# A change to a kernel

A Trainium2 kernel in raw Bass. Each change is traced through the code before it is run; then its result is given, and at the end why.

## The inputs

From the reference program:

~~~python
kernel_name = 'mk_dlrm_tower_d1_rec_r8_e8b203'
~~~

The reference program's inputs, by name, type and shape:

~~~text
dense_ctx: float32 [512, 16]
ids: int32 [512, 48]
tbl_0: float32 [1250, 32]
tbl_1: float32 [125000, 32]
tbl_2: float32 [125000, 32]
tbl_3: float32 [1000, 32]
tbl_4: float32 [125000, 32]
tbl_5: float32 [1000, 32]
tbl_6: float32 [12500, 32]
tbl_7: float32 [1000, 32]
tbl_8: float32 [1250, 32]
tbl_9: float32 [12500, 32]
tbl_10: float32 [1250, 32]
tbl_11: float32 [125000, 32]
tbl_12: float32 [1250, 32]
tbl_13: float32 [1000, 32]
tbl_14: float32 [12500, 32]
tbl_15: float32 [1000, 32]
tbl_16: float32 [1250, 32]
tbl_17: float32 [1000, 32]
tbl_18: float32 [1250, 32]
tbl_19: float32 [1250, 32]
tbl_20: float32 [1250, 32]
tbl_21: float32 [1000, 32]
tbl_22: float32 [12500, 32]
tbl_23: float32 [125000, 32]
tbl_24: float32 [1000, 32]
tbl_25: float32 [12500, 32]
tbl_26: float32 [1000, 32]
tbl_27: float32 [125000, 32]
tbl_28: float32 [1000, 32]
tbl_29: float32 [1000, 32]
tbl_30: float32 [1250, 32]
tbl_31: float32 [12500, 32]
tbl_32: float32 [12500, 32]
tbl_33: float32 [12500, 32]
tbl_34: float32 [1250, 32]
tbl_35: float32 [12500, 32]
tbl_36: float32 [12500, 32]
tbl_37: float32 [1000, 32]
tbl_38: float32 [1250, 32]
tbl_39: float32 [12500, 32]
tbl_40: float32 [1250, 32]
tbl_41: float32 [1250, 32]
tbl_42: float32 [1250, 32]
tbl_43: float32 [1000, 32]
tbl_44: float32 [1250, 32]
tbl_45: float32 [12500, 32]
tbl_46: float32 [12500, 32]
tbl_47: float32 [1250, 32]
W_top1: float32 [208, 512]
b_top1: float32 [512]
W_top2: float32 [512, 256]
b_top2: float32 [256]
W_top3: float32 [256, 1]
L0_rec_W0: float32 [2304, 128]
L0_rec_b0: float32 [128]
L0_rec_W1: float32 [3072, 128]
L0_rec_b1: float32 [128]
~~~

## The kernel

This version passes the check below.

~~~python
import numpy as np
from contextlib import ExitStack
import concourse.bass as bass
from concourse import mybir
F32 = mybir.dt.float32
F32R = mybir.dt.float32r
I32 = mybir.dt.int32
ALU = mybir.AluOpType
ACT = mybir.ActivationFunctionType
AX = mybir.AxisListType
B, F, K, C = 512, 48, 32, 128
HID = C // 2
DENSE = 16
N1, N2 = 512, 256
P = 128
NBLK = B // P
KT = 4
COLS = KT * P
TILES = B * K // COLS
U, V = 8, 16
NA = F // U
NBX, NBY = F // V, HID // V
MIX = NA
SHIFTS = U // 2 + 1
RIGHT = [("x", 1), ("x", 2), ("x", 0), ("x", "mix"), ("y", 0), ("y", 1), ("y", 2), ("y", 3)]
NG, NGX, NGY = len(RIGHT), NBX + 1, NBY
BANKS = 4
assert NGX % BANKS == 0 and NGY % BANKS == 0
PAIRS0 = [((0, 0), (0, 1)), ((0, 1), (2, 3)), ((1, 1), (0, 1)), ((1, 1), (2, 4)), ((2, 3), (0, MIX))]
PAIRS1 = [((NGX + b, NGX + b), (2 * i, 2 * i + 1)) for b in range(NBY) for i in range(NA // 2)]
PAIRS = PAIRS0 + PAIRS1
NP0, NP1, NP = len(PAIRS0), len(PAIRS1), len(PAIRS)
FIRST = [min(j for j in range(NP) if g in PAIRS[j][0]) for g in range(NG)]
LAST = [max(j for j in range(NP) if g in PAIRS[j][0]) for g in range(NG)]
KIND = "PDPNPDPNPDNNPDPNP"
assert len(KIND) == NP
SPLIT = [j for j in range(NP) if KIND[j] != "N"]
NATIVE = [j for j in range(NP) if KIND[j] == "N"]
RING = 6
SLOT = [j % RING for j in range(NP0)] + [j % RING for j in range(NP1)]
assert NP0 <= RING and NP1 % RING == 0
GATHERS_PER_STEP = 7
ROW_BLOCKS = 2
TPB = TILES // NBLK
LEFTS = 3
SP_LOOP_FROM = 5
LOOP_FROM = 5
assert LOOP_FROM % 2 == 1 and TILES % 2 == 0 and (TILES - SP_LOOP_FROM) % LEFTS == 0 and SP_LOOP_FROM >= LEFTS
PE_TRANSPOSE = 1
PE_MIX = 9
PE_RIGHT = [13, 14, 16, 16, 1, 4, 6, 10]
ACT_ROWS = 0
ACT_HIGH_X = 4
ACT_MIX = 10
ACT_RELU0 = 8
ACT_RELU1 = 3
DVE_LOW_Y = 12
DVE_LOW_X = 6
DVE_SUM1 = 4
DVE_SUM0 = 1
DVE_LATE = 2
PICK_RIGHT = {0: 0, 1: 1, 2: 2, 3: 3, "mix": 4}
PICK_MIX = 5
NPICK = 6
def pair_index(s, j):
    if isinstance(s, int):
        if s == 0:
            return j
        if s == TILES:
            return NP * s - NP1 + j - NP0
    return s * NP + (j - NP1)
def count(kinds, s, j):
    n0 = sum(1 for x in range(NP0) if KIND[x] in kinds)
    n1 = sum(1 for x in range(NP0, NP) if KIND[x] in kinds)
    here = sum(1 for x in range(j + 1) if KIND[x] in kinds)
    if isinstance(s, int):
        if s == 0:
            return here
        if s == TILES:
            here -= n0
    return s * (n0 + n1) + (here - n1)
def group_index(s, g):
    if isinstance(s, int):
        if s == 0:
            return g
        if s == TILES:
            return NG * s - NGY + g - NGX
    return s * NG + (g - NGY)
def before(s, j, here):
    at = s if isinstance(s, int) else LOOP_FROM
    x, y = at, j
    while x >= 0:
        y -= 1
        if y < 0:
            x, y = x - 1, NP - 1
        if x >= 0 and present(x, y) and here(y):
            return pair_index(s, j) - (pair_index(at, j) - pair_index(x, y) - 1)
    return None
def present(s, j):
    if isinstance(s, int):
        return 0 <= s <= TILES and not (s == 0 and j >= NP0) and not (s == TILES and j < NP0)
    return True
def steps(engine, step):
    for s in range(-1, LOOP_FROM):
        step(s, s // 2, s % 2)
    with engine.Fori(0, (TILES - 1 - LOOP_FROM) // 2) as i:
        step(i * 2 + LOOP_FROM, i + LOOP_FROM // 2, 1)
        step(i * 2 + LOOP_FROM + 1, i + LOOP_FROM // 2 + 1, 0)
    for s in (TILES - 1, TILES):
        step(s, s // 2, s % 2)
def has(s, lo, hi):
    return not isinstance(s, int) or lo <= s <= hi
def build(nc, ids, dense, tables, w0, b0, w1, b1, wt1, bt1, wt2, bt2, wt3, pick_c, mix_rows_c, factors_c, out):
    with ExitStack() as ctx:
        def sb(name, shape, dt):
            return ctx.enter_context(nc.sbuf_tensor(name, shape, dt))
        def pb(name, shape, dt):
            return ctx.enter_context(nc.psum_tensor(name, shape, dt))
        def sem(name):
            return ctx.enter_context(nc.semaphore(name))
        mix_rows = sb("mix_rows", [P, 2], I32)
        factors = sb("factors", [P, 2], F32)
        idx = sb("idx", [P, NBLK, F], I32)
        rows = sb("rows", [P, F, ROW_BLOCKS * K], F32)
        rows_t = sb("rows_t", [P, KT, P], F32)
        ident = sb("ident", [P, P], F32)
        pick = sb("pick", [P, NPICK, P], F32R)
        xs = sb("xs", [P, COLS], F32R)
        x_full = sb("x_full", [HID, COLS], F32)
        left = sb("left", [P, LEFTS * NA, COLS], F32)
        left_mix = sb("left_mix", [P, COLS], F32)
        y = sb("y", [P, 2, COLS], F32)
        ys = sb("ys", [P, 2, COLS], F32R)
        z = sb("z", [P, 2, COLS], F32)
        prod = sb("prod", [P, RING, 2, COLS], F32)
        prod_hi = sb("prod_hi", [P, RING, 2, COLS], F32R)
        prod_lo = sb("prod_lo", [P, RING, 2, COLS], F32R)
        w_full = sb("w_full", [P, max(1, len(NATIVE)), 2, C], F32)
        w_hi = sb("w_hi", [P, len(SPLIT), 2, C], F32R)
        w_lo = sb("w_lo", [P, len(SPLIT), 2, C], F32R)
        sums0 = sb("sums0", [P, TILES // 2, P], F32)
        sums1 = sb("sums1", [P, TILES // 2, P], F32)
        bias0 = sb("bias0", [P, 1], F32)
        bias1 = sb("bias1", [P, 1], F32)
        top1 = sb("top1", [P, 2, N1], F32)
        top2 = sb("top2", [P, N1 // P, N2], F32)
        top3 = sb("top3", [P, N2 // P], F32)
        tbias1 = sb("tbias1", [P, N1 // P], F32)
        tbias2 = sb("tbias2", [P, N2 // P], F32)
        dense_in = sb("dense_in", [P, NBLK, DENSE], F32)
        h_in = sb("h_in", [P, 2, B], F32)
        h1 = left[:, 0:N1 // P, :]
        h2 = left[:, NA:NA + N2 // P, :]
        y_out = z[0:1, 0, :]
        pick_f = sums1[:, 0:NPICK, :]
        w0_fg = prod[:, 0:3].rearrange("p r e c -> p (r e c)")[:, 0:NA * NBX * C] \
            .rearrange("p (a b c) -> p a b c", a=NA, b=NBX)
        w0_gf = prod[:, 3:6].rearrange("p r e c -> p (r e c)")[:, 0:NA * NBX * C] \
            .rearrange("p (a b c) -> p a b c", a=NA, b=NBX)
        w1_fh = left[:, 0:NA].rearrange("p a c -> p (a c)").rearrange("p (a b c) -> p a b c", a=NA, b=NBY)
        w0_mix = left[:, NA, 0:2 * C].rearrange("p (o c) -> p o c", o=2)
        def weight(j):
            found = []
            for g, a in zip(*PAIRS[j]):
                of, b = RIGHT[g]
                found.append(w0_mix[:, 0, :] if a == MIX else (w0_fg if of == "x" else w1_fh)[:, a, b, :])
            return found
        acc0 = pb("acc0", [P, COLS], F32)
        acc1 = pb("acc1", [P, COLS], F32)
        right = pb("right", [P, BANKS, COLS], F32)
        stage = pb("stage", [P, 2, COLS], F32)
        ids_in = sem("ids_in")
        gathered = [sem(f"gathered{m}") for m in range(NBLK)]
        x_stored = sem("x_stored")
        x_saved = sem("x_saved")
        left_in = sem("left_in")
        w0_in = sem("w0_in")
        w1_in = sem("w1_in")
        mix_in = sem("mix_in")
        mix_w_in = sem("mix_w_in")
        factors_in = sem("factors_in")
        pick_in = sem("pick_in")
        small_in = sem("small_in")
        dense_inn = sem("dense_inn")
        consts = sem("consts")
        picks = sem("picks")
        pad0 = sem("pad0")
        w_sum = sem("w_sum")
        w_his = sem("w_his")
        w_los = sem("w_los")
        dense_t = sem("dense_t")
        dense_c = sem("dense_c")
        zeroed = sem("zeroed")
        tile_in = sem("tile_in")
        rows_t_ready = sem("rows_t_ready")
        transposed = sem("transposed")
        x_hi = sem("x_hi")
        x_lo = sem("x_lo")
        mix_made = sem("mix_made")
        mix_ready = sem("mix_ready")
        right_ready = sem("right_ready")
        multiplied = sem("multiplied")
        hi_ready = sem("hi_ready")
        lo_by_dve = sem("lo_by_dve")
        lo_by_pool = sem("lo_by_pool")
        contracted = sem("contracted")
        y_ready = sem("y_ready")
        y_hi = sem("y_hi")
        y_lo = sem("y_lo")
        z_ready = sem("z_ready")
        summed0 = sem("summed0")
        summed1 = sem("summed1")
        h_ready = sem("h_ready")
        top_mm = sem("top_mm")
        top_act = sem("top_act")
        stored = sem("stored")
        block = ctx.enter_context(nc.Block())
        x_dram = nc.dram_tensor("x_dram", (LEFTS, F, COLS), F32, kind="Internal").ap()
        W0_DMAS = 2 * sum(2 * b + 1 for b in range(NBX))
        W1_DMAS = NA * NBY
        @block.sync
        def _(sp):
            sp.dma_start(idx[:], ids.rearrange("(m p) f -> p m f", p=P)).then_inc(ids_in, 16)
            sp.dma_start(mix_rows[:], mix_rows_c).then_inc(mix_in, 16)
            sp.dma_start(factors[:], factors_c).then_inc(factors_in, 16)
            sp.dma_start(pick_f, pick_c).then_inc(pick_in, 16)
            sp.dma_start(dense_in[:], dense.rearrange("(m p) d -> p m d", p=P)).then_inc(dense_inn, 16)
            for b in range(NBX):
                for a in range(2 * b + 1):
                    sp.dma_start(w0_fg[:, a, b, :], w0.rearrange("(a u b v) c -> a b v u c", a=NA, u=U, b=NBX)[a, b]) \
                        .then_inc(w0_in, 16)
                    sp.dma_start(w0_gf[:, a, b, :], w0.rearrange("(b v a u) c -> a b v u c", b=NBX, v=V, a=NA)[a, b]) \
                        .then_inc(w0_in, 16)
            sp.dma_start(bias0[:], b0.rearrange("(p o) -> p o", o=1)).then_inc(small_in, 16)
            sp.dma_start(bias1[:], b1.rearrange("(p o) -> p o", o=1)).then_inc(small_in, 16)
            sp.dma_start(tbias1[:], bt1.rearrange("(p n) -> p n", p=P)).then_inc(small_in, 16)
            sp.dma_start(tbias2[:], bt2.rearrange("(p n) -> p n", p=P)).then_inc(small_in, 16)
            sp.dma_start(top3[:], wt3.rearrange("(p n) o -> p (n o)", p=P)).then_inc(small_in, 16)
            sp.dma_start(top2[:], wt2.rearrange("(p n) c -> p n c", p=P)).then_inc(small_in, 16)
            sp.dma_start(top1[:, 1, :], wt1[HID:HID + P, :]).then_inc(small_in, 16)
            sp.wait_ge(zeroed, 1)
            sp.dma_start(top1[HID:P, 0, :], wt1[0:HID, :]).then_inc(small_in, 16)
            sp.dma_start(top1[0:DENSE, 0, :], wt1[HID + P:HID + P + DENSE, :]).then_inc(small_in, 16)
            def save_and_copy(tile, slot, first=False):
                sp.wait_ge(x_stored, tile(1, 1))
                sp.dma_start(x_dram[slot], x_full[0:F, :]).then_inc(x_saved, 16)
                sp.wait_ge(x_saved, tile(16, 16))
                if first:
                    sp.wait_ge(left_in, 16 * NA)
                for a in range(NA):
                    sp.dma_start(left[:, slot * NA + a, :],
                                 x_dram[slot, U * a:U * (a + 1), :].unsqueeze(0).broadcast_to([V, U, COLS])) \
                        .then_inc(left_in, 16)
            for t in range(SP_LOOP_FROM):
                save_and_copy(lambda a, b, t=t: a * t + b, t % LEFTS, t == 1)
            with sp.Fori(0, (TILES - SP_LOOP_FROM) // LEFTS) as i:
                for n in range(LEFTS):
                    save_and_copy(lambda a, b, n=n: i * (a * LEFTS) + (a * (SP_LOOP_FROM + n) + b),
                                  (SP_LOOP_FROM + n) % LEFTS)
            sp.wait_ge(top_act, 3)
            sp.dma_start(out.rearrange("b o -> o b"), y_out).then_inc(stored, 16)
            sp.wait_ge(stored, 16)
        @block.gpsimd
        def _(pool):
            def gather(m, f):
                nc.gpsimd.indirect_dma_start(
                    rows[:, f, m % ROW_BLOCKS * K:(m % ROW_BLOCKS + 1) * K], None, tables[f],
                    bass.IndirectOffsetOnAxis(ap=idx[:, m, f:f + 1], axis=0)).then_inc(gathered[m], 16)
            pool.wait_ge(ids_in, 16)
            nc.gpsimd.memset(ident[:], 0.0).then_inc(consts, 1)
            pool.wait_ge(consts, 1)
            nc.gpsimd.affine_select(out=ident[:], in_=ident[:], compare_op=ALU.not_equal, fill=1.0, base=0,
                                    pattern=[[-1, P]], channel_multiplier=1).then_inc(consts, 1)
            pool.wait_ge(mix_in, 16)
            for f in range(F):
                gather(0, f)
                if f in (8, 9):
                    nc.gpsimd.indirect_dma_start(
                        w0_mix[:, f - 8, :], None, w0,
                        bass.IndirectOffsetOnAxis(ap=mix_rows[:, f - 8:f - 7], axis=0)).then_inc(mix_w_in, 16)
            def step(s, gathers=()):
                pairs = [j for j in range(NP) if KIND[j] == "P" and present(s, j)]
                gathers = list(gathers)
                for j in pairs:
                    for m, f in gathers[:1]:
                        gather(m, f)
                    gathers = gathers[1:]
                    pool.wait_ge(hi_ready, count("DP", s, j))
                    nc.gpsimd.tensor_tensor(prod_lo[:, SLOT[j]], prod[:, SLOT[j]],
                                            prod_hi[:, SLOT[j]].bitcast(F32), ALU.subtract) \
                        .then_inc(lo_by_pool, 1)
                for m, f in gathers:
                    gather(m, f)
            def admit():
                pool.sem_inc(tile_in, 1)
            pool.wait_ge(gathered[0], 16 * F)
            for t in range(TPB):
                admit()
            queue = [(m, f) for m in range(1, NBLK) for f in range(F)]
            last_gather_step = (NBLK - 1) * TPB
            for s in range(last_gather_step):
                m = s // TPB + 1
                mine = [q for q in queue if q[0] == m][:GATHERS_PER_STEP]
                queue = [q for q in queue if q not in mine]
                if mine and mine[0][1] == 0 and m >= ROW_BLOCKS:
                    pool.wait_ge(rows_t_ready, (m - ROW_BLOCKS + 1) * TPB)
                step(s, mine)
                if s % TPB == TPB - 2:
                    pool.wait_ge(gathered[m], 16 * F)
                    for t in range(TPB):
                        admit()
            assert not queue
            with pool.Fori(last_gather_step, TILES) as s:
                step(s)
            step(TILES)
        @block.tensor
        def _(pe):
            pe.wait_ge(consts, 2)
            pe.wait_ge(dense_inn, 16)
            for m in range(NBLK):
                last = nc.tensor.transpose(acc0[0:DENSE, m * P:(m + 1) * P], dense_in[:, m, :], ident[:])
            last.then_inc(dense_t, 1)
            pe.wait_ge(picks, 1)
            pe.wait_ge(w_his, 1)
            pe.wait_ge(w_los, 1)
            pe.wait_ge(dense_c, 1)
            def transpose(t):
                pe.wait_ge(rows_t_ready, t + 1)
                if has(t, 1, TILES):
                    pe.wait_ge(x_stored, t)
                    pe.wait_ge(x_hi, t)
                    pe.wait_ge(x_lo, t)
                for k in range(KT):
                    last = nc.tensor.transpose(stage[:, 0, k * P:(k + 1) * P], rows_t[:, k, :], ident[:])
                last.then_inc(transposed, 1)
            def make_mix(t):
                pe.wait_ge(x_hi, t + 1)
                pe.wait_ge(x_lo, t + 1)
                if has(t, 1, TILES):
                    pe.wait_ge(mix_ready, t)
                nc.tensor.matmul(stage[:, 1, :], pick[:, PICK_MIX, :], xs[:], start=True, stop=True) \
                    .then_inc(mix_made, 1)
            def make_right(s, par, g):
                done = before(s, FIRST[g], lambda j: any(x != g and (x - g) % BANKS == 0 for x in PAIRS[j][0]))
                if done is not None:
                    pe.wait_ge(multiplied, done)
                if g == NGX:
                    pe.wait_ge(y_hi, s)
                    pe.wait_ge(y_lo, s)
                src = xs[:] if g < NGX else ys[:, (par + 1) % 2, :]
                nc.tensor.matmul(right[:, g % BANKS, :], pick[:, PICK_RIGHT[RIGHT[g][1]], :], src,
                                 start=True, stop=True).then_inc(right_ready, 1)
            def contract(s, j):
                layer = int(j >= NP0)
                acc = (acc0, acc1)[layer][:]
                first, final = (j == 0, j == NP0 - 1) if layer == 0 else (j == NP0, j == NP - 1)
                if j == 0 and has(s, 1, TILES):
                    pe.wait_ge(y_ready, s)
                    pe.wait_ge(y_hi, s)
                if j == NP0 and has(s, 2, TILES):
                    pe.wait_ge(z_ready, s - 1)
                slot = SLOT[j]
                if KIND[j] == "N":
                    pe.wait_ge(multiplied, pair_index(s, j) + 1)
                    n = NATIVE.index(j)
                    for e in range(2):
                        last = nc.tensor.matmul(acc, w_full[:, n, e, :], prod[:, slot, e, :],
                                                start=(first and e == 0), stop=(final and e == 1))
                else:
                    n = SPLIT.index(j)
                    pe.wait_ge(hi_ready, count("DP", s, j))
                    for e in range(2):
                        nc.tensor.matmul(acc, w_hi[:, n, e, :], prod_hi[:, slot, e, :],
                                         start=(first and e == 0), stop=False)
                        nc.tensor.matmul(acc, w_lo[:, n, e, :], prod_hi[:, slot, e, :], start=False, stop=False)
                    if KIND[j] == "D":
                        pe.wait_ge(lo_by_dve, count("D", s, j))
                    else:
                        pe.wait_ge(lo_by_pool, count("P", s, j))
                    for e in range(2):
                        last = nc.tensor.matmul(acc, w_hi[:, n, e, :], prod_lo[:, slot, e, :],
                                                start=False, stop=(final and e == 1))
                last.then_inc(contracted, 1)
            def step(s, half, par):
                for j in range(NP):
                    for ahead in (0, 1):
                        t = s + ahead
                        if not has(t, 0, TILES - 1):
                            continue
                        here = j + NP * (1 - ahead)
                        if PE_TRANSPOSE == here and has(t, 2, TILES):
                            transpose(t)
                        if PE_MIX == here and has(t, 1, TILES):
                            make_mix(t)
                        for g in range(NGX):
                            if PE_RIGHT[g] == here and has(t, 1, TILES):
                                make_right(t, (par + ahead) % 2, g)
                    for g in range(NGX, NG):
                        if PE_RIGHT[g] == j and has(s, 1, TILES):
                            make_right(s, par, g)
                    if present(s, j):
                        contract(s, j)
            transpose(0)
            make_mix(0)
            for g in range(NGX):
                make_right(0, 0, g)
            transpose(1)
            steps(pe, step)
            pe.wait_ge(small_in, 16 * 9)
            pe.wait_ge(h_ready, 3)
            banks = [acc0[:], acc1[:], stage[:, 0, :], stage[:, 1, :]]
            for n in range(N1 // P):
                for c in range(2):
                    last = nc.tensor.matmul(banks[n], top1[:, c, :].rearrange("p (m n) -> p n m", m=P)[:, n, :],
                                            h_in[:, c, :], start=(c == 0), stop=(c == 1))
            last.then_inc(top_mm, 1)
            pe.wait_ge(top_act, 1)
            for n in range(N2 // P):
                for c in range(N1 // P):
                    last = nc.tensor.matmul(right[:, n, :],
                                            top2[:, c, :].rearrange("p (m n) -> p n m", m=P)[:, n, :],
                                            h1[:, c, :], start=(c == 0), stop=(c == N1 // P - 1))
            last.then_inc(top_mm, 1)
            pe.wait_ge(top_act, 2)
            for c in range(N2 // P):
                last = nc.tensor.matmul(right[0:1, 2, :], top3[:, c:c + 1], h2[:, c, :],
                                        start=(c == 0), stop=(c == N2 // P - 1))
            last.then_inc(top_mm, 1)
        @block.vector
        def _(dve):
            nc.vector.memset(rows_t[:], 0.0).then_inc(pad0, 1)
            nc.vector.memset(top1[:, 0, :], 0.0)
            nc.vector.memset(h_in[:, 0, :], 0.0).then_inc(zeroed, 1)
            dve.wait_ge(pick_in, 16)
            nc.vector.tensor_copy(pick[:], pick_f).then_inc(picks, 1)
            dve.wait_ge(zeroed, 1)
            dve.wait_ge(dense_t, 1)
            nc.vector.tensor_copy(h_in[0:DENSE, 0, :], acc0[0:DENSE, :]).then_inc(dense_c, 1)
            dve.wait_ge(w0_in, 16 * W0_DMAS)
            for b in range(NBX):
                nc.vector.tensor_tensor(w0_fg[:, 0:2 * b + 1, b, :], w0_fg[:, 0:2 * b + 1, b, :],
                                        w0_gf[:, 0:2 * b + 1, b, :], ALU.add).then_inc(w_sum, 1)
            dve.wait_ge(mix_w_in, 32)
            nc.vector.tensor_tensor(w0_mix[:, 0, :], w0_mix[:, 0, :], w0_mix[:, 1, :], ALU.add).then_inc(w_sum, 1)
            dve.wait_ge(factors_in, 16)
            dve.wait_ge(w_sum, NBX + 1)
            for b in range(NBX):
                nc.vector.tensor_scalar(w0_fg[:, 2 * b, b, :], w0_fg[:, 2 * b, b, :], factors[:, 0:1], None,
                                        ALU.mult).then_inc(w_sum, 1)
            nc.vector.tensor_scalar(w0_mix[:, 0, :], w0_mix[:, 0, :], factors[:, 1:2], None, ALU.mult) \
                .then_inc(w_sum, 1)
            dve.wait_ge(w_his, 1)
            dve.wait_ge(w1_in, 16 * W1_DMAS)
            for n, j in enumerate(SPLIT):
                for e, w in enumerate(weight(j)):
                    last = nc.vector.tensor_tensor(w_lo[:, n, e, :], w, w_hi[:, n, e, :].bitcast(F32),
                                                   ALU.subtract)
            last.then_inc(w_los, 1)
            def low_x(t):
                dve.wait_ge(x_stored, t + 1)
                dve.wait_ge(x_hi, t + 1)
                nc.vector.tensor_tensor(xs[HID:P, :], x_full[:], xs[0:HID, :].bitcast(F32),
                                        ALU.subtract).then_inc(x_lo, 1)
            def low_y(s, par):
                dve.wait_ge(y_hi, s + 1)
                dve.wait_ge(y_ready, s + 1)
                nc.vector.tensor_tensor(ys[HID:P, par, :], y[0:HID, par, :], ys[0:HID, par, :].bitcast(F32),
                                        ALU.subtract).then_inc(y_lo, 1)
            def multiply(s, lb, j):
                g, a = PAIRS[j]
                if j in FIRST:
                    dve.wait_ge(right_ready, group_index(s, max(g)) + 1)
                if j == 0:
                    dve.wait_ge(left_in, 16 * NA * (s + 1))
                if MIX in a:
                    dve.wait_ge(mix_ready, s + 1)
                free = before(s, j, lambda x: SLOT[x] == SLOT[j])
                if free is not None:
                    dve.wait_ge(contracted, free)
                if MIX in a:
                    for e in range(2):
                        last = nc.vector.tensor_tensor(
                            prod[:, SLOT[j], e, :], right[:, g[e] % BANKS, :],
                            left_mix[:] if a[e] == MIX else one(left, lb[0] * NA + a[e]), ALU.mult)
                    last.then_inc(multiplied, 1)
                    return
                x = g[0] % BANKS
                if g[0] == g[1]:
                    r = right[:, x, :].unsqueeze(1).broadcast_to([P, 2, COLS])
                else:
                    r = right[:, x:x + 2, :]
                two = left[:, bass.ds(lb[j >= NP0] * NA + a[0], 2, a[1] - a[0]), :]
                nc.vector.tensor_tensor(prod[:, SLOT[j]], r, two, ALU.mult).then_inc(multiplied, 1)
            def one(tensor, n):
                return tensor[:, bass.ds(n, 1), :].rearrange("p o c -> p (o c)")
            def low(s, j):
                dve.wait_ge(hi_ready, count("DP", s, j))
                nc.vector.tensor_tensor(prod_lo[:, SLOT[j]], prod[:, SLOT[j]],
                                        prod_hi[:, SLOT[j]].bitcast(F32), ALU.subtract).then_inc(lo_by_dve, 1)
            def sum_over_k(src, dst):
                return nc.vector.tensor_reduce(dst, src.rearrange("p t (k b) -> p b (t k)", k=KT), AX.X, ALU.add)
            def sum0(s, half):
                dve.wait_ge(y_ready, s)
                sum_over_k(y[HID:P], sums0[HID:P, bass.ds(half - 1, 1), :].rearrange("p o b -> p (o b)")) \
                    .then_inc(summed0, 1)
            def sum1(s, half):
                dve.wait_ge(z_ready, s - 1)
                sum_over_k(z[:], sums1[:, bass.ds(half - 1, 1), :].rearrange("p o b -> p (o b)")) \
                    .then_inc(summed1, 1)
            def step(s, half, par):
                late = []
                lb = (s % LEFTS, (s + LEFTS - 1) % LEFTS)
                for j in range(NP):
                    if present(s, j):
                        multiply(s, lb, j)
                    while late and (late[0] <= j - DVE_LATE or not present(s, j)):
                        low(s, late.pop(0))
                    if present(s, j) and KIND[j] == "D":
                        late.append(j)
                    if j == DVE_SUM0 and par == 0 and has(s, 2, TILES):
                        sum0(s, half)
                    if j == DVE_SUM1 and par == 1 and has(s, 3, TILES):
                        sum1(s, half)
                    if j == DVE_LOW_Y and has(s, 0, TILES - 1):
                        low_y(s, par)
                    if j == DVE_LOW_X and has(s, 1, TILES - 2):
                        low_x(s + 1)
                while late:
                    low(s, late.pop(0))
            low_x(0)
            low_x(1)
            steps(dve, step)
            per = TILES // 2 // NBLK
            dve.wait_ge(summed0, TILES // 2)
            dve.wait_ge(dense_c, 1)
            nc.vector.tensor_reduce(h_in[HID:P, 0, :].rearrange("p (m b) -> p m b", m=NBLK),
                                    sums0[HID:P].rearrange("p (m t) b -> p m b t", t=per),
                                    AX.X, ALU.add).then_inc(h_ready, 1)
            sum1(TILES + 1, TILES // 2)
            dve.wait_ge(summed1, TILES // 2)
            nc.vector.tensor_reduce(h_in[:, 1, :].rearrange("p (m b) -> p m b", m=NBLK),
                                    sums1[:].rearrange("p (m t) b -> p m b t", t=per),
                                    AX.X, ALU.add).then_inc(h_ready, 2)
        @block.scalar
        def _(act):
            for b in range(NBY):
                for a in range(NA):
                    act.dma_start(w1_fh[:, a, b, :], w1.rearrange("(a u b v) c -> a b v u c", a=NA, u=U, b=NBY)[a, b]) \
                        .then_inc(w1_in, 16)
            act.wait_ge(w_sum, 2 * (NBX + 1))
            act.wait_ge(w1_in, 16 * W1_DMAS)
            for j in range(NP):
                for e, w in enumerate(weight(j)):
                    if j in NATIVE:
                        last = nc.scalar.copy(w_full[:, NATIVE.index(j), e, :], w)
                    else:
                        last = nc.scalar.copy(w_hi[:, SPLIT.index(j), e, :], w)
            last.then_inc(w_his, 1)
            act.wait_ge(pad0, 1)
            act.wait_ge(small_in, 16 * 9)
            act.wait_ge(w_los, 1)
            def take_rows(t):
                act.wait_ge(tile_in, t + 1)
                if has(t, 1, TILES):
                    act.wait_ge(transposed, t)
                nc.scalar.copy(rows_t[:, :, 0:F],
                               rows[:, :, bass.ds(t % (ROW_BLOCKS * TPB) * KT, KT)].rearrange("p f k -> p k f")) \
                    .then_inc(rows_t_ready, 1)
            def high_x(t):
                act.wait_ge(transposed, t + 1)
                if has(t, 1, TILES):
                    act.wait_ge(right_ready, group_index(t - 1, NGX - 1) + 1)
                nc.scalar.copy(xs[0:HID, :], stage[0:HID, 0, :]).then_inc(x_hi, 1)
                if has(t, 1, TILES):
                    act.wait_ge(x_saved, 16 * t)
                nc.scalar.copy(x_full[:], stage[0:HID, 0, :]).then_inc(x_stored, 1)
            def store_mix(t):
                act.wait_ge(mix_made, t + 1)
                if has(t, 1, TILES):
                    act.wait_ge(multiplied, pair_index(t - 1, NP0 - 1) + 1)
                nc.scalar.copy(left_mix[:], stage[:, 1, :]).then_inc(mix_ready, 1)
            def high(s, j):
                act.wait_ge(multiplied, pair_index(s, j) + 1)
                nc.scalar.copy(prod_hi[:, SLOT[j]], prod[:, SLOT[j]]).then_inc(hi_ready, 1)
            def relu0(s, half, par):
                act.wait_ge(contracted, pair_index(s, NP0 - 1) + 1)
                if has(s, 2, TILES):
                    act.wait_ge(summed0, half)
                    act.wait_ge(right_ready, group_index(s - 1, NG - 1) + 1)
                    act.wait_ge(y_lo, s - 1)
                nc.scalar.activation(ys[0:HID, par, :], acc0[0:HID, :], ACT.Relu, bias=bias0[0:HID]) \
                    .then_inc(y_hi, 1)
                nc.scalar.activation(y[:, par, :], acc0[:], ACT.Relu, bias=bias0[:]).then_inc(y_ready, 1)
            def relu1(s, half, par):
                act.wait_ge(contracted, pair_index(s - 1, NP - 1) + 1)
                if has(s, 4, TILES + 1):
                    act.wait_ge(summed1, half - 1)
                nc.scalar.activation(z[:, par, :], acc1[:], ACT.Relu, bias=bias1[:]).then_inc(z_ready, 1)
            def step(s, half, par):
                for j in range(NP):
                    if KIND[j] != "N" and present(s, j):
                        high(s, j)
                    if j == ACT_RELU1 and has(s, 2, TILES):
                        relu1(s, half, par)
                    if j == ACT_RELU0 and has(s, 0, TILES - 1):
                        relu0(s, half, par)
                    for ahead in (0, 1):
                        t = s + ahead
                        if not has(t, 0, TILES - 1):
                            continue
                        here = j + NP * (1 - ahead)
                        if ACT_ROWS == here and has(t, 2, TILES):
                            take_rows(t)
                        if ACT_HIGH_X == here and has(t, 2, TILES):
                            high_x(t)
                        if ACT_MIX == here:
                            store_mix(t)
            for t in (0, 1):
                take_rows(t)
                high_x(t)
            steps(act, step)
            relu1(TILES + 1, (TILES + 1) // 2, (TILES + 1) % 2)
            banks = [acc0[:], acc1[:], stage[:, 0, :], stage[:, 1, :]]
            act.wait_ge(top_mm, 1)
            for n in range(N1 // P):
                last = nc.scalar.activation(h1[:, n, :], banks[n], ACT.Relu, bias=tbias1[:, n:n + 1])
            last.then_inc(top_act, 1)
            act.wait_ge(top_mm, 2)
            for n in range(N2 // P):
                last = nc.scalar.activation(h2[:, n, :], right[:, n, :], ACT.Relu, bias=tbias2[:, n:n + 1])
            last.then_inc(top_act, 1)
            act.wait_ge(top_mm, 3)
            nc.scalar.copy(y_out, right[0:1, 2, :]).then_inc(top_act, 1)
def constants():
    picks = np.zeros((P, NPICK, P), np.float32)
    mix_rows = np.zeros((P, 2), np.int32)
    factors = np.ones((P, 2), np.float32)
    def set_pick(n, p, feature):
        picks[feature, n, p] = picks[HID + feature, n, p] = 1.0
    for p in range(P):
        for b in range(NBY):
            set_pick(PICK_RIGHT[b], p, V * b + p // U)
        d, i, block = p // (U * NBX), p // NBX % U, p % NBX
        if d < SHIFTS:
            f, g = V * block + U + i, V * block + U + (i + d) % U
            set_pick(PICK_MIX, p, f)
            set_pick(PICK_RIGHT["mix"], p, g)
            mix_rows[p] = f * F + g, g * F + f
            factors[p, 1] = 0.5 if d in (0, U // 2) else 1.0
        factors[p, 0] = 0.5 if p // U < U else 1.0
    return picks, mix_rows, factors
def kernel(**inputs):
    import concourse.bacc as bacc
    from concourse.bass_utils import run_bass_kernel_spmd
    nc = bacc.Bacc("TRN2", target_bir_lowering=False, num_devices=1)
    arrays = {}
    def put(name, a=None):
        a = np.ascontiguousarray(inputs[name] if a is None else a)
        arrays["in_" + name] = a
        return nc.dram_tensor("in_" + name, a.shape, mybir.dt.from_np(a.dtype), kind="ExternalInput").ap()
    out = nc.dram_tensor("out_y", (B, 1), F32, kind="ExternalOutput").ap()
    tables = [put(f"tbl_{f}") for f in range(F)]
    picks, mix_rows, factors = constants()
    build(nc, put("ids"), put("dense_ctx"), tables, put("L0_rec_W0"), put("L0_rec_b0"), put("L0_rec_W1"),
          put("L0_rec_b1"), put("W_top1"), put("b_top1"), put("W_top2"), put("b_top2"), put("W_top3"),
          put("picks", picks), put("mix_rows", mix_rows), put("factors", factors), out)
    r = run_bass_kernel_spmd(nc, [arrays], core_ids=[0])
    return r.results[0]["out_y"]
~~~

## The check

Each version is built for the chip and then run in the instruction-level simulator with its race detector on. The run must end, and the outputs must be finite and agree with the reference within bounds. A version can fail by a data race, a semaphore race, a deadlock, NaN or inf, wrong values, a read of memory that it has not written, or a refusal by the build. The simulator fills memory that was never written with NaN and refuses most reads of bytes that still belong to an earlier tile. The race detector takes semaphore waits and drains, with what follows from them, as order. Queue order serves between TensorE's matmuls and transposes, except in the row-tile case below; on another engine it does not order a compute instruction's write after an earlier compute instruction's read, whatever the distance. It also counts as data races, when nothing orders them, two engines on one PSUM bank and 32-partition quadrant, reads included; two matmuls from different row tiles of one tiling mode into one bank and quadrant; and two Pool instructions in which different Q7 cores both read or both write the same 16 partitions, the cores being counted from each operand's start partition. A wait on an engine's compute instruction covers its earlier compute instructions. Most reads of SBUF or PSUM bytes last written under another tensor's name are refused, padding included.

## Change 1, to the kernel above

~~~diff
--- before.py
+++ after.py
@@ -22,6 +22,8 @@
 NBX, NBY = F // V, HID // V
 MIX = NA
 SHIFTS = U // 2 + 1
+MIX_RUNS = [(d * U * NBX + i * NBX, n, V // 2 + i, V // 2 + (i + d) % U)
+            for d in range(SHIFTS) for i, n in ((0, U - d), (U - d, d)) if n]
 RIGHT = [("x", 1), ("x", 2), ("x", 0), ("x", "mix"), ("y", 0), ("y", 1), ("y", 2), ("y", 3)]
 NG, NGX, NGY = len(RIGHT), NBX + 1, NBY
 BANKS = 4
@@ -59,6 +61,7 @@
 DVE_SUM1 = 4
 DVE_SUM0 = 1
 DVE_LATE = 2
+PE_RIGHT_TILE_1 = [3, 3, 4, 5]
 PICK_RIGHT = {0: 0, 1: 1, 2: 2, 3: 3, "mix": 4}
 PICK_MIX = 5
 NPICK = 6
@@ -110,7 +113,7 @@
         step(s, s // 2, s % 2)
 def has(s, lo, hi):
     return not isinstance(s, int) or lo <= s <= hi
-def build(nc, ids, dense, tables, w0, b0, w1, b1, wt1, bt1, wt2, bt2, wt3, pick_c, mix_rows_c, factors_c, out):
+def build(nc, ids, dense, tables, w0, b0, w1, b1, wt1, bt1, wt2, bt2, wt3, pick_c, factors_c, out):
     with ExitStack() as ctx:
         def sb(name, shape, dt):
             return ctx.enter_context(nc.sbuf_tensor(name, shape, dt))
@@ -118,7 +121,6 @@
             return ctx.enter_context(nc.psum_tensor(name, shape, dt))
         def sem(name):
             return ctx.enter_context(nc.semaphore(name))
-        mix_rows = sb("mix_rows", [P, 2], I32)
         factors = sb("factors", [P, 2], F32)
         idx = sb("idx", [P, NBLK, F], I32)
         rows = sb("rows", [P, F, ROW_BLOCKS * K], F32)
@@ -176,7 +178,7 @@
         left_in = sem("left_in")
         w0_in = sem("w0_in")
         w1_in = sem("w1_in")
-        mix_in = sem("mix_in")
+        mix_zero = sem("mix_zero")
         mix_w_in = sem("mix_w_in")
         factors_in = sem("factors_in")
         pick_in = sem("pick_in")
@@ -221,7 +223,6 @@
         @block.sync
         def _(sp):
             sp.dma_start(idx[:], ids.rearrange("(m p) f -> p m f", p=P)).then_inc(ids_in, 16)
-            sp.dma_start(mix_rows[:], mix_rows_c).then_inc(mix_in, 16)
             sp.dma_start(factors[:], factors_c).then_inc(factors_in, 16)
             sp.dma_start(pick_f, pick_c).then_inc(pick_in, 16)
             sp.dma_start(dense_in[:], dense.rearrange("(m p) d -> p m d", p=P)).then_inc(dense_inn, 16)
@@ -271,13 +272,8 @@
             pool.wait_ge(consts, 1)
             nc.gpsimd.affine_select(out=ident[:], in_=ident[:], compare_op=ALU.not_equal, fill=1.0, base=0,
                                     pattern=[[-1, P]], channel_multiplier=1).then_inc(consts, 1)
-            pool.wait_ge(mix_in, 16)
             for f in range(F):
                 gather(0, f)
-                if f in (8, 9):
-                    nc.gpsimd.indirect_dma_start(
-                        w0_mix[:, f - 8, :], None, w0,
-                        bass.IndirectOffsetOnAxis(ap=mix_rows[:, f - 8:f - 7], axis=0)).then_inc(mix_w_in, 16)
             def step(s, gathers=()):
                 pairs = [j for j in range(NP) if KIND[j] == "P" and present(s, j)]
                 gathers = list(gathers)
@@ -393,7 +389,8 @@
                         if PE_MIX == here and has(t, 1, TILES):
                             make_mix(t)
                         for g in range(NGX):
-                            if PE_RIGHT[g] == here and has(t, 1, TILES):
+                            place = NP + PE_RIGHT_TILE_1[g] if isinstance(t, int) and t == 1 else PE_RIGHT[g]
+                            if place == here and has(t, 1, TILES):
                                 make_right(t, (par + ahead) % 2, g)
                     for g in range(NGX, NG):
                         if PE_RIGHT[g] == j and has(s, 1, TILES):
@@ -428,6 +425,7 @@
             last.then_inc(top_mm, 1)
         @block.vector
         def _(dve):
+            nc.vector.memset(w0_mix, 0.0).then_inc(mix_zero, 1)
             nc.vector.memset(rows_t[:], 0.0).then_inc(pad0, 1)
             nc.vector.memset(top1[:, 0, :], 0.0)
             nc.vector.memset(h_in[:, 0, :], 0.0).then_inc(zeroed, 1)
@@ -440,7 +438,7 @@
             for b in range(NBX):
                 nc.vector.tensor_tensor(w0_fg[:, 0:2 * b + 1, b, :], w0_fg[:, 0:2 * b + 1, b, :],
                                         w0_gf[:, 0:2 * b + 1, b, :], ALU.add).then_inc(w_sum, 1)
-            dve.wait_ge(mix_w_in, 32)
+            dve.wait_ge(mix_w_in, 16 * 2 * len(MIX_RUNS))
             nc.vector.tensor_tensor(w0_mix[:, 0, :], w0_mix[:, 0, :], w0_mix[:, 1, :], ALU.add).then_inc(w_sum, 1)
             dve.wait_ge(factors_in, 16)
             dve.wait_ge(w_sum, NBX + 1)
@@ -547,6 +545,13 @@
                 for a in range(NA):
                     act.dma_start(w1_fh[:, a, b, :], w1.rearrange("(a u b v) c -> a b v u c", a=NA, u=U, b=NBY)[a, b]) \
                         .then_inc(w1_in, 16)
+            act.wait_ge(mix_zero, 1)
+            for o in range(2):
+                for p, n, f, g in MIX_RUNS:
+                    row = (f * F + g, g * F + f)[o]
+                    act.dma_start(w0_mix[p:p + NBX * n, o, :],
+                                  bass.AP(w0.tensor, w0.offset + row * C,
+                                          [[(F + 1) * C, n], [V * (F + 1) * C, NBX], [1, C]])).then_inc(mix_w_in, 16)
             act.wait_ge(w_sum, 2 * (NBX + 1))
             act.wait_ge(w1_in, 16 * W1_DMAS)
             for j in range(NP):
@@ -633,7 +638,6 @@
             nc.scalar.copy(y_out, right[0:1, 2, :]).then_inc(top_act, 1)
 def constants():
     picks = np.zeros((P, NPICK, P), np.float32)
-    mix_rows = np.zeros((P, 2), np.int32)
     factors = np.ones((P, 2), np.float32)
     def set_pick(n, p, feature):
         picks[feature, n, p] = picks[HID + feature, n, p] = 1.0
@@ -645,10 +649,9 @@
             f, g = V * block + U + i, V * block + U + (i + d) % U
             set_pick(PICK_MIX, p, f)
             set_pick(PICK_RIGHT["mix"], p, g)
-            mix_rows[p] = f * F + g, g * F + f
             factors[p, 1] = 0.5 if d in (0, U // 2) else 1.0
         factors[p, 0] = 0.5 if p // U < U else 1.0
-    return picks, mix_rows, factors
+    return picks, factors
 def kernel(**inputs):
     import concourse.bacc as bacc
     from concourse.bass_utils import run_bass_kernel_spmd
@@ -660,9 +663,9 @@
         return nc.dram_tensor("in_" + name, a.shape, mybir.dt.from_np(a.dtype), kind="ExternalInput").ap()
     out = nc.dram_tensor("out_y", (B, 1), F32, kind="ExternalOutput").ap()
     tables = [put(f"tbl_{f}") for f in range(F)]
-    picks, mix_rows, factors = constants()
+    picks, factors = constants()
     build(nc, put("ids"), put("dense_ctx"), tables, put("L0_rec_W0"), put("L0_rec_b0"), put("L0_rec_W1"),
           put("L0_rec_b1"), put("W_top1"), put("b_top1"), put("W_top2"), put("b_top2"), put("W_top3"),
-          put("picks", picks), put("mix_rows", mix_rows), put("factors", factors), out)
+          put("picks", picks), put("factors", factors), out)
     r = run_bass_kernel_spmd(nc, [arrays], core_ids=[0])
     return r.results[0]["out_y"]
~~~

### Trace

1. Hunks in order.
 - `MIX_RUNS` is new: start partition, length, first f, first g.
 - `PE_RIGHT_TILE_1 = [3, 3, 4, 5]` is new.
 - `mix_rows` goes as a build parameter, an SBUF tensor, a DMA, and in `constants()` and `kernel()`.
 - Semaphore `mix_in` becomes `mix_zero`. Pool loses its wait on `mix_in` and its two indirect DMAs into `w0_mix`.
 - PE uses `NP + PE_RIGHT_TILE_1[g]` as the place of tile 1's four x groups (`right` banks 0 to 3, `right_ready`).
 - DVE gains a first instruction, `memset(w0_mix, 0.0)`. Its wait on `mix_w_in` becomes `16 * 2 * len(MIX_RUNS)`.
 - ACT gains a wait on `mix_zero` and a set of DMAs into `w0_mix`.

2. Do the runs match the old row table? U=8, V=16, NBX=3, SHIFTS=5, F=48. The old code has p = 24d + 3i + block, f = 16·block+8+i, g = 16·block+8+(i+d)%8. For d=0 the run (0, 8, 8, 8) stays and the empty one is filtered. For d=1 the runs are (24, 7, 8, 9) and (45, 1, 15, 8). For d=4 they are (96, 4, 8, 12) and (108, 4, 12, 8), ending at partition 120. Inside a run both f and g rise by 1 with i and by 16 with block, so the row rises by 49 and by 16·49. The source pattern `[[(F + 1) * C, n], [V * (F + 1) * C, NBX], [1, C]]` walks i outside and block inside, as p does. The highest row is 47·48+47 = 2303 of 2304, in bounds. The values are right, with o=1 swapping f and g at the same steps.

3. Are the DMAs legal? The SBUF side is `w0_mix[p:p + NBX * n, o, :]`, with partitions in dim 0 and 128 contiguous elements after it, so no later dim steps partitions. The Trainium skill bars only that form on the SBUF side. The DRAM side has three dims with 512-byte rows. Element counts agree: 3n·128 on each side.

4. Are the bytes of `w0_mix` ordered? DVE memsets all 128 partitions and increments `mix_zero`. ACT waits for 1, then issues 9 runs × 2 = 18 DMAs. DVE waits for 16·18 = 288, the full total, so no partial count can satisfy it. Partitions 120 to 127 are covered by the memset, which precedes the DMAs through `mix_zero` and so precedes the read after `mix_w_in`. The name is `left` throughout. ACT's earlier w1 DMAs write `left` slots 0 to 5, while `w0_mix` lies in slot 6, so they are disjoint. SP's copy of x into slot 6 needs `x_stored`, which ACT raises only after `w_los`, unchanged.

5. Does the weight preamble form a cycle? DVE's memset waits for nothing. ACT issues its DMAs, then waits for `w_sum` 8. DVE gives 3+1+3+1 = 8 after `mix_w_in`, `w0_in`, and `dense_t` from PE, which needs only `consts` and `dense_inn`. No cycle there. Pool's removed wait covered only the indirect DMAs' index tile; `gather(0, f)` still follows `ids_in`.

6. Now the PE placement. NP0=5, NP1=12, NP=17. In `step(s)`, `here = j + NP * (1 - ahead)`: with ahead=1, t=s+1 and here=j; with ahead=0, t=s and here=j+17. Before the change tile 1's groups sat at 13, 14, 16, 16, that is in step 0 at j=13, 14, 16, 16. After it the places are 20, 20, 21, 22. Step 0 with ahead=1 has here up to 16 and meets none. They come in step 1 with ahead=0, at j=3, 3, 4, 5. Does anything earlier in step 1 need them?

7. Count by hand. The prologue runs `make_right(0, 0, g)` four times, so `right_ready` = 4. Step -1 makes none, since t=0 fails `has(t, 1, TILES)`. Step 0 now makes none for t=1, and its y groups fail `has(s, 1, TILES)`. PE enters step 1 with `right_ready` = 4.

8. PE at step 1, j=0: no place equals 17, and `PE_RIGHT[4]` is 1, so no group is made. `present(1, 0)` holds and `contract(1, 0)` runs. Its waits on `y_ready` 1 and `y_hi` 1 are met: ACT's relu0(0) needs `contracted` 5, from the five contractions of step 0. Tile 0 itself can run because its four groups and mix exist. KIND[0] is "P", so PE waits `hi_ready` for count("DP", 1, 0). n0 = 4 (PDP·P), n1 = 8, here = 1, giving 12 + (1 − 8) = 5. ACT made 4 in step 0.

9. Who gives the fifth? ACT's `high(1, 0)` waits `multiplied` for pair_index(1, 0)+1 = 17 − 12 + 1 = 6. DVE's five multiplications of step 0 make 5. DVE's `multiply(1, 0)` has g=(0,0), j=0 is in FIRST, and it waits `right_ready` for group_index(1, 0)+1 = 8 − 4 + 1 = 5. The value is 4. The increment that DVE counts as the fifth is the x group of tile 1, placed on PE's in-order queue at j=3, behind `contract(1, 0)`.

10. Can another path free it? Only `make_right` increments `right_ready`; PE executes waits in program order and the wait on `hi_ready` sits ahead. Only `high` increments `hi_ready`, and ACT's next one is `high(1, 0)`. The cycle is PE → ACT → DVE → PE, independent of timing. Even past j=0, group 4 at j=1 would precede groups 0 to 3, but that point is not reached.

11. Could another fault come before this? High_x(1) in ACT's prologue waits `right_ready` 4, which is met. `make_mix(1)` in step 0 at j=9 waits `x_hi` 2, `x_lo` 2 and `mix_ready` 1, all reachable. No new unordered access appears up to the stop, and the new DMAs are ordered by step 4.

12. Weighing: the mix weight loads are sound in address, count and order. The tile 1 placement gives a certain circular wait at the first pair of step 1 on every schedule. The forecast is a hang, with `right_ready` stuck at 4.

Verdict before the run: it deadlocks (chance of passing: 2 in 100).

### Result

The version deadlocked.

~~~text
DeadlockException: Deadlock detected!
simulate(): machine quiescent with 19 timeline(s) still parked — deadlock:
  Core 0: ACT waits for DVE, DVE waits for PE, PE waits for ACT.
  The program has branches, so an instruction said to be still to come may never run.
  Core 0: ACT is stuck at I-3449 (TensorCopy, kernel.py:589): multiplied (Sem133) is 5 and must be >= 6. DVE I-2636 (TensorTensor, kernel.py:491) would add 1, but comes 1 instruction after I-2635, where DVE is stuck; 130 more instructions would add to it.
  Core 0: DVE is stuck at I-2635 (EventSemaphore, just before
~~~

## Trying a fix

Step 9 holds: ACT's I-3449 is `high(1, 0)`, with `multiplied` at 5 and needing 6; DVE parks at I-2635, whose cut line likely names `right_ready`. `NP +` is the fault. Without it, groups 1 and 2 need places 4 and 5, after tile 0's reads by pairs 3 and 4.

~~~diff
--- before.py
+++ after.py
@@ -62,5 +62,5 @@
 DVE_SUM0 = 1
 DVE_LATE = 2
-PE_RIGHT_TILE_1 = [3, 3, 4, 5]
+PE_RIGHT_TILE_1 = [3, 4, 5, 5]
 PICK_RIGHT = {0: 0, 1: 1, 2: 2, 3: 3, "mix": 4}
 PICK_MIX = 5
@@ -390,5 +390,5 @@
                             make_mix(t)
                         for g in range(NGX):
-                            place = NP + PE_RIGHT_TILE_1[g] if isinstance(t, int) and t == 1 else PE_RIGHT[g]
+                            place = PE_RIGHT_TILE_1[g] if isinstance(t, int) and t == 1 else PE_RIGHT[g]
                             if place == here and has(t, 1, TILES):
                                 make_right(t, (par + ahead) % 2, g)
~~~

Tile 1's groups are made in step 0, so `right_ready` reaches 8 before `contract(1, 0)`. Last reads of tile 0's groups are pairs 1, 3, 4 and 4; contractions before places 3, 4, 5 and 5 cover them. The risk is `xs`, read before `make_mix(1)` waits: `low_x(1)` precedes every multiplication on DVE, so the earlier contractions cover it too. The values of the 18 mix loads remain untried by the run, but their order and counts agree. Chance of passing: 92 in 100.

The patched version passed the check.

The run confirms that the cycle is gone and that the simulator accepts the early places and the mix loads; the patched version was not run on a chip. The patch cures the fault and adds no wait. It gives up the change's places 3 and 4 for groups 1 and 2. No run tested the list without the `NP +` edit, or that edit alone. Place 17 for all four groups, just ahead of `contract(1, 0)`, would also break the cycle (not run). The cause's reading of the cut line was a guess, marked likely.

## Why change 1 failed

On one in-order queue a wait must not sit ahead of an instruction without which it cannot be met, directly or through other engines; the rule comes from the code. Here `contract(1, 0)` waits for `hi_ready` from ACT, and that increment needs `right_ready` from PE by way of DVE. Before the change, places 13, 14, 16, 16 put tile 1's groups in step 0, ahead of `contract(1, 0)` and behind all five contractions of step 0, which also freed the banks although `before` returns None there. The circular wait holds on every schedule, so a chip would hang too (not run).

The trace in hindsight. Steps 6 to 9 decided it, and their places and counts recount correctly. Step 10 rightly finds no other supplier of the missing increments.

The message confirms the engines in the ring and the `multiplied` value. The patched version keeps the new mix weight DMAs and passes, which supports the soundness found in steps 2 to 4 for the simulator. In step 3, "bars only that form" claims too much: the Trainium skill's page on DMA also warns against an SBUF pattern that runs past the end of its tensor inside a partition. These loads stay inside `left`, so the step's conclusion stands. No step rested on a left-out line or a guess.

To carry over. When a software-pipelined producer gets a new place number, convert it to step and j, then look on the producer's own queue for the first wait that needs its increment, through other engines too, and count the semaphores along that chain. If the place moves earlier, also find the wait that frees the overwritten bank and the one that covers the operand.
